# A change to a kernel

A Trainium2 kernel in Tile. Each change is traced through the code before it is run; then its result is given, and at the end why.

## The kernel

This version passes the check below. Parts that the changes do not touch are left out, as marked.

~~~python
from contextlib import ExitStack
import numpy as np
import concourse.bass as bass
import concourse.tile as tile
from concourse import mybir
from concourse._compat import with_exitstack
F32 = mybir.dt.float32
I32 = mybir.dt.int32
BF16 = mybir.dt.bfloat16
AF = mybir.ActivationFunctionType
ALU = mybir.AluOpType
AX = mybir.AxisListType
P = 128
B, S, D = 32, 128, 128
BB = 4
TB = BB * S
NB = B // BB
SB = 4
NS = NB // SB
NT = B * S // P
H = 512
NC = H // P
E0, EF, E1 = 4, 8, 8
NHEAD = S // 3
NPROP = S - 2 * NHEAD
ORDER = np.r_[0:NHEAD, 2 * NHEAD : S, NHEAD : 2 * NHEAD]
NO_WRIST = (0, NHEAD + NPROP)
NO_HEAD = (NHEAD, S)
SEEN = ((0, S), NO_WRIST, NO_HEAD, (0, S))
NSEEN = float(NHEAD + NPROP)
NSLOT = 2 * B + E0
NPAIR = NSLOT // 2
PAIR = (("w1", H), ("w2", NC * D), ("mask", S), ("eb1", NC), ("eb2", 1))
COLS = (
    ("sb1", NC), ("sb2", 1), ("b1", NC), ("b2", 1),
    ("gate_w", 3 * E0), ("cond", B), ("time_w", 2 * E0), ("wr", 32), ("r1x", 32), ("r1t", E1),
    ("u1", 32), ("u2", NC * 32),
    ("slot", NSLOT), ("odd", B // 2), ("earlier", B), ("batch", 1),
)
COLS32 = (("v1", H), ("v2", D))
ROWS = (("gate_b", E0), ("time_b", 2 * E0), ("rbias", E1))
def columns(cols):
    out, at = {}, 0
    for name, n in cols:
        out[name] = slice(at, at + n)
        at += n
    return out, at
AT, NCOLS = columns(COLS)
AT32, NCOLS32 = columns(COLS32)
ATROW, NROW = columns(ROWS)
ATP, NPCOLS = columns(PAIR)
# ... lines 52 to 55 left out
):
    nc = tc.nc
    V = nc.vector
    cpool = ctx.enter_context(tc.tile_pool(name="const", bufs=1))
    wpool = ctx.enter_context(tc.tile_pool(name="weights", bufs=1))
    apool = ctx.enter_context(tc.tile_pool(name="acts", bufs=1))
    work = ctx.enter_context(tc.tile_pool(name="work", bufs=2))
    dram = ctx.enter_context(tc.tile_pool(name="dram", bufs=1, space=bass.MemoryType.DRAM))
    psum = ctx.enter_context(tc.tile_pool(name="psum", bufs=1, space=bass.MemoryType.PSUM))
    def mm_tile(name):
        return psum.tile([P, TB], F32, tag="mm", name=name, bufs=6)
    def y_tile(name):
        return psum.tile([P, TB], F32, tag="y", name=name, bufs=2)
    def const(shape, name, dtype=F32):
        return cpool.tile(shape, dtype, tag=name, name=name)
    par = const([P, NCOLS], "par")
    par32 = const([P, NCOLS32], "par32")
    rows = const([P, NROW], "rows")
    sw1_t = wpool.tile([P, H], F32, tag="sw1", name="sw1_t")
    sw2_t = wpool.tile([P, NC, D], F32, tag="sw2", name="sw2_t")
    wg_t = wpool.tile([P, EF, H], F32, tag="wg", name="wg_t")
    wu_t = wpool.tile([P, EF, H], F32, tag="wu", name="wu_t")
    wd_t = wpool.tile([P, EF, NC, D], F32, tag="wd", name="wd_t")
    xall = apool.tile([P, NB * TB], F32, tag="x", name="xall")
    c0all = apool.tile([P, NB * TB], F32, tag="c", name="c0all")
    xT = [xall[:, b * TB : (b + 1) * TB] for b in range(NB)]
    c0T = [c0all[:, b * TB : (b + 1) * TB] for b in range(NB)]
    ident = const([P, P], "ident")
    nc.scalar.dma_start(out=sw1_t, in_=sw1)
    nc.sync.dma_start(out=xT[0], in_=x[0])
    nc.scalar.dma_start(out=par, in_=packed)
    nc.sync.dma_start(out=xT[1], in_=x[1])
    nc.sync.dma_start(out=sw2_t, in_=sw2.rearrange("(c p) d -> p c d", p=P))
    for blk in range(2, NB):
        nc.sync.dma_start(out=xT[blk], in_=x[blk])
    nc.sync.dma_start(out=rows, in_=row.partition_broadcast(P))
    nc.sync.dma_start(out=ident, in_=eye)
# ... lines 93 to 98 left out
    downs_t = [work.tile([P, TB], F32, tag="fin", name=f"downs{i}", bufs=4) for i in range(3)]
    for to, w in zip(downs_t, (s_w2, r_w2[: E1 // 2], r_w2[E1 // 2 :])):
        n = w.shape[0]
        nc.sync.dma_start(out=to.rearrange("p (e f) -> p e f", e=n), in_=w.rearrange("e d f -> d e f"))
    def col(name, i=0, n=1):
        return par[:, AT[name].start + i : AT[name].start + i + n]
    ones = const([B, P], "ones")
    nc.gpsimd.memset(ones, 1.0)
    zero = const([P, D // 2], "zero", BF16)
    nc.gpsimd.memset(zero, 0.0)
    tri = const([P, E1, E1], "tri")
    nc.gpsimd.memset(tri, 0.0)
    for e in range(1, E1):
        nc.gpsimd.memset(tri[:, e, :e], 1.0)
    def batches(t):
        return t.rearrange("p (b t) -> p b t", b=BB)
    def top2(scores, n, T, E, tag):
        shape = [n, T, E, E]
        gt = work.tile(shape, F32, tag=f"gt{tag}", name=f"gt{tag}", bufs=1)
        eq = work.tile(shape, F32, tag=f"eq{tag}", name=f"eq{tag}", bufs=1)
        others = scores.unsqueeze(2).to_broadcast(shape)
        own = scores.unsqueeze(3).to_broadcast(shape)
        before = tri[:n, :E, :E].unsqueeze(1).to_broadcast(shape)
        V.tensor_tensor(gt, others, own, ALU.is_gt)
        V.tensor_tensor(eq, others, own, ALU.is_equal)
        V.tensor_tensor(eq, eq, before, ALU.mult)
        V.tensor_tensor(gt, gt, eq, ALU.add)
        rank = work.tile([n, T, E], F32, tag=f"rank{tag}", name=f"rank{tag}")
        V.tensor_reduce(rank, gt, AX.X, ALU.add)
        mask = work.tile([n, T, E], F32, tag=f"mask{tag}", name=f"mask{tag}")
        V.tensor_scalar(mask, rank, 1.5, None, ALU.is_lt)
        return mask
    def pipelined(units, up, down, after=None):
        held = up(*units[0])
        for i, unit in enumerate(units):
            nxt = up(*units[i + 1]) if i + 1 < len(units) else None
            down(*unit, held)
            if after is not None:
                after(*unit)
            held = nxt
# ... lines 139 to 141 left out
    full, hp, wp, head, prop, wrist = (const([P, B], n) for n in ("full", "hp", "wp", "hd", "pr", "wr"))
    def sums(blk):
        xb = batches(xT[blk])
        at = slice(blk * BB, (blk + 1) * BB)
        lo = 0
        for to, n in ((head, NHEAD), (prop, NPROP), (wrist, NHEAD)):
            V.tensor_reduce(to[:, at], xb[:, :, lo : lo + n], AX.X, ALU.add)
            lo += n
    between = {}
    def before(*point):
        for do in between.pop(point, ()):
            do()
    def by_columns(ps, w, x, n):
        for at in range(0, P, n):
            own = slice(at, at + n)
            nc.tensor.matmul(ps[own, :], lhsT=w[:, own], rhs=x, start=True, stop=True)
    fold = const([P, 4 + E1, 32], "fold")
    def fold_down():
        ps = mm_tile("fold_ps")
        downs = [t[:, i * P : (i + 1) * P] for t in downs_t for i in range(4)]
        for k, w in enumerate(downs):
            nc.tensor.matmul(ps[:, 32 * k : 32 * (k + 1)], lhsT=w, rhs=par[:, AT["u1"]], start=True, stop=True)
        flat = fold.rearrange("p k r -> p (k r)")
        V.tensor_scalar(flat[:, : 4 * 32], ps[:, : 4 * 32], 0.125, None, ALU.mult)
        V.tensor_scalar(flat[:, 4 * 32 :], ps[:, 4 * 32 : 12 * 32], 0.25, None, ALU.mult)
    def hidden(ps, h, rhs, w, bias, unit):
        for c in range(NC):
            before("up", *unit, c)
            nc.tensor.matmul(ps[c], lhsT=w[:, c * P : (c + 1) * P], rhs=rhs, start=True, stop=True)
            nc.scalar.activation(h[:, c, :], ps[c], AF.Gelu_apprx_tanh, bias=bias[:, c : c + 1])
    def project(w, h, n, name, unit=()):
        y = y_tile(name)
        for c in range(NC):
            before("down", *unit, c)
            nc.tensor.matmul(y[:, :n], lhsT=w[:, c, :], rhs=h[:, c, :n], start=(c == 0), stop=(c == NC - 1))
        return y
    FIRST = NB - 3
    def shared_up(blk):
        h = work.tile([P, NC, TB], F32, tag="h", name=f"hs0_{blk}", bufs=3)
        ps = [mm_tile(f"us_{blk}_{c}") for c in range(NC)]
        hidden(ps, h, xT[blk], sw1_t, col("sb1", 0, NC), ("s", blk))
        if blk < 2:
            for b in range(4 * blk, 4 * blk + 4):
                sums(b)
        return h
    def shared_down(blk, h):
        y = project(sw2_t, h, TB, f"ys_{blk}", ("s", blk))
        if blk >= FIRST:
            V.scalar_tensor_tensor(c0T[blk], y, col("sb2"), c0T[blk], ALU.add, ALU.add)
        else:
            V.tensor_scalar(c0T[blk], y, col("sb2"), None, ALU.add)
    gl = const([B, 1, E0], "gl")
    gl2 = gl.rearrange("p o e -> p (o e)")
    tsb = const([B, E1], "tsb")
    def cond_gates():
        V.tensor_tensor(hp, head, prop, ALU.add)
        V.tensor_tensor(wp, wrist, prop, ALU.add)
        V.tensor_tensor(full, hp, wrist, ALU.add)
        V.tensor_scalar(full, full, 1.0 / S, None, ALU.mult)
        V.tensor_scalar(hp, hp, 1.0 / NSEEN, None, ALU.mult)
        V.tensor_scalar(wp, wp, 1.0 / NSEEN, None, ALU.mult)
        gps = mm_tile("gate_ps")
        for i, agg in enumerate((full, hp, wp)):
            nc.tensor.matmul(
                gps[:B, :E0], lhsT=agg, rhs=col("gate_w", i * E0, E0), start=(i == 0), stop=(i == 2)
            )
        mps = mm_tile("mod_ps")
        nc.tensor.matmul(mps[:B, : 2 * E0], lhsT=sT, rhs=col("time_w", 0, 2 * E0), start=True, stop=True)
        tps = mm_tile("t_ps")
        nc.tensor.matmul(tps[:B, :E1], lhsT=cT, rhs=col("r1t", 0, E1), start=True, stop=True)
        V.tensor_copy(tsb, tps[:B, :E1])
        mod = const([B, 2 * E0], "mod")
        stat = const([B, 4], "stat")
        V.tensor_tensor(gl2, gps[:B, :E0], rows[:B, ATROW["gate_b"]], ALU.add)
        V.tensor_tensor(mod, mps[:B, : 2 * E0], rows[:B, ATROW["time_b"]], ALU.add)
        V.tensor_scalar(mod[:, :E0], mod[:, :E0], 1.0, None, ALU.add)
        V.tensor_tensor(gl2, gl2, mod[:, :E0], ALU.mult)
        V.tensor_tensor(gl2, gl2, mod[:, E0:], ALU.add)
        V.tensor_reduce(stat[:, 0:1], gl2, AX.X, ALU.max)
        V.tensor_scalar(gl2, gl2, stat[:, 0:1], None, ALU.subtract)
        nc.scalar.activation(gl2, gl2, AF.Exp)
        V.tensor_reduce(stat[:, 1:2], gl2, AX.X, ALU.add)
        V.reciprocal(stat[:, 2:3], stat[:, 1:2])
        V.tensor_scalar(gl2, gl2, stat[:, 2:3], None, ALU.mult)
        chosen = top2(gl, B, 1, E0, "c")
        V.tensor_tensor(gl, gl, chosen, ALU.mult)
        V.tensor_reduce(stat[:, 3:4], gl2, AX.X, ALU.add)
        V.tensor_scalar(stat[:, 3:4], stat[:, 3:4], 1e-08, None, ALU.add)
        V.reciprocal(stat[:, 2:3], stat[:, 3:4])
        V.tensor_scalar(gl2, gl2, stat[:, 2:3], None, ALU.mult)
        held["chosen"] = chosen.rearrange("p o e -> p (o e)")
    gate_of = const([P, NSLOT], "gate_of")
    batch_at = const([1, NSLOT], "batch_at", I32)
    expert_at = const([1, NPAIR + 2], "expert_at", I32)
    slot_sums = const([B, 2 * NSLOT + NPAIR], "slot_sums")
    def schedule():
        chosen = held["chosen"]
        ps = mm_tile("order_ps")
        earlier = par[:B, AT["earlier"]]
        nc.tensor.matmul(ps[:B, :E0], lhsT=earlier, rhs=chosen, start=True, stop=True)
        nc.tensor.matmul(ps[:B, E0 : 2 * E0], lhsT=ones[:, :B], rhs=chosen, start=True, stop=True)
        n = const([B, 2 * E0], "n")
        pos = const([B, E0], "pos")
        odd = const([B, E0, B // 2], "odd")
        V.tensor_copy(n, ps[:B, : 2 * E0])
        total = n[:, E0:]
        shape = [B, E0, B // 2]
        V.tensor_tensor(
            odd, total.unsqueeze(2).to_broadcast(shape),
            par[:B, AT["odd"]].unsqueeze(1).to_broadcast(shape), ALU.is_equal,
        )
        V.tensor_reduce(pos, odd, AX.X, ALU.add)
        V.tensor_tensor(total, total, pos, ALU.add)
        shape = [B, E0, E0]
        off = const(shape, "off")
        V.tensor_tensor(off, tri[:B, :E0, :E0], total.unsqueeze(1).to_broadcast(shape), ALU.mult)
        V.tensor_reduce(pos, off, AX.X, ALU.add)
        V.tensor_tensor(pos, pos, n[:, :E0], ALU.add)
        shape = [B, E0, NSLOT]
        at = work.tile(shape, F32, tag="gtr", name="at", bufs=1)
        part = work.tile(shape, F32, tag="eqr", name="part", bufs=1)
        sums = slot_sums
        V.tensor_tensor(
            at, pos.unsqueeze(2).to_broadcast(shape),
            par[:B, AT["slot"]].unsqueeze(1).to_broadcast(shape), ALU.is_equal,
        )
        V.tensor_tensor(at, at, chosen.unsqueeze(2).to_broadcast(shape), ALU.mult)
        V.tensor_tensor(part, at, gl2.unsqueeze(2).to_broadcast(shape), ALU.mult)
        V.tensor_reduce(sums[:, :NSLOT], part.rearrange("p e s -> p s e"), AX.X, ALU.add)
        V.tensor_reduce(sums[:, NSLOT : 2 * NSLOT], at.rearrange("p e s -> p s e"), AX.X, ALU.add)
        V.tensor_scalar(
            sums[:, NSLOT : 2 * NSLOT], sums[:, NSLOT : 2 * NSLOT], par[:B, AT["batch"]], None, ALU.mult
        )
        first = at.rearrange("p e (q t) -> p e t q", t=2)[:, :, 0, :]
        pairs = sums[:, 2 * NSLOT :]
        V.tensor_scalar(pairs, first[:, 1, :], float(P), None, ALU.mult)
        for e in range(2, E0):
            V.scalar_tensor_tensor(pairs, first[:, e, :], float(e * P), pairs, ALU.mult, ALU.add)
    def spread_slots():
        ps = mm_tile("slots_ps")
        n = slot_sums.shape[-1]
        nc.tensor.matmul(ps[:, :n], lhsT=ones, rhs=slot_sums, start=True, stop=True)
        V.tensor_copy(batch_at, ps[:1, NSLOT : 2 * NSLOT])
        V.tensor_copy(expert_at[:, :NPAIR], ps[:1, 2 * NSLOT : n])
        V.tensor_copy(expert_at[:, NPAIR:], ps[:1, n - 2 : n])
        V.tensor_copy(gate_of, ps[:, :NSLOT])
        for q in range(NW - 1):
            fetch(q)
        for q in range(AHEAD):
            gather(q)
    tl = const([P, B, E1], "tl")
    def spread_times():
        diag = const([B, B, E1], "diag")
        V.tensor_tensor(
            diag, tsb.unsqueeze(1).to_broadcast([B, B, E1]),
            ident[:B, :B].unsqueeze(2).to_broadcast([B, B, E1]), ALU.mult,
        )
        ps = mm_tile("tl_ps")
        n = B * E1
        nc.tensor.matmul(ps[:, :n], lhsT=ones, rhs=diag.rearrange("p a b -> p (a b)"), start=True, stop=True)
        V.tensor_copy(tl.rearrange("p a b -> p (a b)"), ps[:, :n])
    def registers(of, i, engine, top):
        return nc.values_load_multi_w_load_instructions(
            of[:, i : i + 4], engines=[engine], min_val=0, max_val=top,
            skip_runtime_bounds_check_because="sums of 0/1 times constants, within bounds by construction",
        )[1]
    weights, slots, batch = {}, {}, {}
    def fetch(q):
        if q % 4 == 0:
            batch["e"] = registers(expert_at, q, mybir.EngineType.SP, (E0 - 1) * P)
        w = wpool.tile([P, NPCOLS], F32, tag=f"w{q % NW}", name=f"w_{q}")
        nc.sync.dma_start(out=w, in_=experts[bass.ds(batch["e"][q % 4], P), :])
        weights[q] = w
    def gather(q):
        if q % 2 == 0:
            regs = registers(batch_at, 2 * q, mybir.EngineType.DVE, (B - 1) * S)
            batch[q], batch[q + 1] = regs[:2], regs[2:]
        x = work.tile([P, 2, S], F32, tag="bc", name=f"x_{q}", bufs=4)
        for i, at in enumerate(batch[q]):
            V.tensor_copy(x[:, i, :], xall[:, bass.ds(at, S)])
        slots[q] = x
    NW = 4
    AHEAD = 2
    def pair_up(q):
        if q + NW - 1 < NPAIR:
            fetch(q + NW - 1)
        if q + AHEAD < NPAIR:
            gather(q + AHEAD)
        w, x = weights[q], slots.pop(q)
        h = work.tile([P, NC, 2 * S], F32, tag="h", name=f"h0_{q}", bufs=3)
        ps = [mm_tile(f"u_{q}_{c}")[:, : 2 * S] for c in range(NC)]
        hidden(ps, h, x.rearrange("p s t -> p (s t)"), w[:, ATP["w1"]], w[:, ATP["eb1"]], ("p", q))
        return h
    def pair_down(q, h):
        w = weights.pop(q)
        y = project(w[:, ATP["w2"]].rearrange("p (c d) -> p c d", c=NC), h, 2 * S, f"y0_{q}")
        t = work.tile([P, 2, S], F32, tag="tmp", name=f"t0_{q}", bufs=3)
        V.scalar_tensor_tensor(
            t, y[:, : 2 * S].rearrange("p (s t) -> p s t", s=2), w[:, ATP["eb2"]],
            w[:, ATP["mask"]].unsqueeze(1).to_broadcast([P, 2, S]), ALU.add, ALU.mult,
        )
        for i, at in enumerate(batch.pop(q)):
            acc = c0all[:, bass.ds(at, S)]
            s = 2 * q + i
            V.scalar_tensor_tensor(acc, t[:, i, :], gate_of[:, s : s + 1], acc, ALU.mult, ALU.add)
    lg = const([P, NT, 2 * EF], "lg")
    def logits_ahead(name, w, src, sb):
        ps = mm_tile(f"{name}_ps{sb}")
        for j in range(SB):
            nc.tensor.matmul(ps[32 * j : 32 * (j + 1), :], lhsT=w, rhs=src[SB * sb + j], start=True, stop=True)
        t = work.tile([P, TB], F32, tag="lgT", name=f"{name}T{sb}", bufs=1)
        V.tensor_copy(t, ps)
        held[name, sb] = t
    def logits(name, w, src, sb):
        if (name, sb) not in held:
            logits_ahead(name, w, src, sb)
        t = held.pop((name, sb))
        back = mm_tile(f"{name}_b{sb}")
        for b in range(BB):
            nc.tensor.transpose(back[:, b * P : (b + 1) * P], t[:, b * S : (b + 1) * S], ident)
        return back.rearrange("p (b j r) -> p j b r", b=BB, j=SB)
    def of_sb(t, sb):
        return t[:, sb * SB * BB : (sb + 1) * SB * BB, :]
    def split(t):
        return t.rearrange("p (j b) e -> p j b e", b=BB)
    def gates_to_dram(kind, sb):
        gates, name = held.pop((kind, sb)), f"{kind}g{sb}"
        ps = mm_tile(f"{name}_ps")
        nc.tensor.transpose(ps[:, :P], gates.rearrange("p e b -> p (e b)"), ident)
        t = work.tile([P, P], F32, tag="gsb", name=f"{name}_sb", bufs=1)
        V.tensor_copy(t, ps[:, :P])
        d = dram.tile([P, P], F32, tag=name, name=name)
        nc.sync.dma_start(out=d, in_=t)
        in_dram[kind, sb] = d.rearrange("(g k b) t -> k g (b t)", g=2, k=4)
    def ffn_logits(sb):
        l = of_sb(lg, sb)
        V.tensor_copy(split(l), logits("lg", par[:, AT["wr"]], c0T, sb)[:, :, :, : 2 * EF])
        n = SB * BB
        groups = l.rearrange("p t (g e) -> p (t g) e", g=2)
        mx = work.tile([P, 2 * n], F32, tag="mx", name=f"mx{sb}", bufs=1)
        V.tensor_reduce(mx, groups, AX.X, ALU.max)
        V.tensor_tensor(groups, groups, mx.unsqueeze(2).to_broadcast([P, 2 * n, EF]), ALU.subtract)
        V.tensor_scalar(l[:, :, EF:], l[:, :, EF:], 10.0, None, ALU.mult)
    def ffn_gates(sb):
        l = of_sb(lg, sb)
        n = SB * BB
        groups = l.rearrange("p t (g e) -> p (t g) e", g=2)
        shape = [P, 2 * n, EF]
        mx = work.tile([P, 2 * n], F32, tag="mx", name=f"sm{sb}", bufs=1)
        cw = work.tile([P, n, EF], F32, tag="cw", name=f"cw{sb}", bufs=1)
        cwT = work.tile([P, EF, n], F32, tag="cwT", name=f"cwT{sb}", bufs=1)
        nc.scalar.activation(l, l, AF.Exp)
        V.tensor_reduce(mx, groups, AX.X, ALU.add)
        V.reciprocal(mx, mx)
        V.tensor_tensor(groups, groups, mx.unsqueeze(2).to_broadcast(shape), ALU.mult)
        V.tensor_tensor(cw, l[:, :, :EF], l[:, :, EF:], ALU.mult)
        V.tensor_reduce(mx[:, :n], cw, AX.X, ALU.add)
        V.tensor_scalar(mx[:, :n], mx[:, :n], 1e-09, None, ALU.add)
        V.reciprocal(mx[:, :n], mx[:, :n])
        V.tensor_tensor(
            cwT.rearrange("p e b -> p b e"), cw, mx[:, :n].unsqueeze(2).to_broadcast([P, n, EF]), ALU.mult
        )
        held["f", sb] = cwT
    def fetch_rows(blk):
        sb, j = divmod(blk, SB)
        t = work.tile([P, 2, TB], F32, tag="gT", name=f"fgT{blk}")
        for k in range(4):
            nc.sync.dma_start(
                out=t[32 * k : 32 * k + 1, :, :], in_=in_dram["f", sb][k : k + 1, :, j * TB : (j + 1) * TB]
            )
        return t
    held, in_dram, fgates = {}, {}, {}
    def first_rows():
        gates_to_dram("f", 0)
        fgates[0] = fetch_rows(0)
    between.update({
        ("up", "s", 2, 2): [cond_gates],
        ("up", "s", 3, 0): [schedule],
        ("down", "s", 2, 3): [spread_slots],
        ("down", "s", 3, 1): [spread_times],
        ("down", "s", FIRST, 2): [fold_down],
        ("up", "s", FIRST + 1, 2): [lambda: logits_ahead("lg", par[:, AT["wr"]], c0T, 0)],
        ("down", "s", FIRST, 0): [lambda: ffn_logits(0)],
        ("down", "s", FIRST, 3): [lambda: ffn_gates(0)],
        ("down", "s", FIRST + 1, 0): [first_rows],
    })
    L0 = {"s": (shared_up, shared_down), "p": (pair_up, pair_down)}
    units = [("s", b) for b in range(FIRST)] + [("p", q) for q in range(NPAIR)]
    units += [("s", b) for b in range(FIRST, NB)]
    for b in range(FIRST, NB):
        nc.gpsimd.memset(c0T[b], 0.0)
    pipelined(units, lambda k, i: L0[k][0](i), lambda k, i, h: L0[k][1](i, h))
    def spread(row, name):
        bc = work.tile([P, TB], F32, tag="bc", name=name, bufs=4)
        nc.gpsimd.partition_broadcast(bc, row)
        return bc
    def glu(ps_gate, ps_up, h, name):
        s = work.tile([P, TB], F32, tag="sg", name=name, bufs=4)
        nc.scalar.activation(s, ps_gate, AF.Silu)
        V.tensor_tensor(h, s, ps_up, ALU.mult)
    l1 = const([P, NT, E1], "l1")
    HALF = TB // 2
    a_sums = [wpool.tile([P, EF, 2, D // 2], F32, tag=f"w{i}", name=f"a_sum{i}") for i in range(3)]
    upper = slice(D // 2, D)
    lower = slice(0, D // 2)
    def a_quarters(e):
        w = wd_t[:, e]
        a11, a12, a21, a22 = (w[:, k, m] for m in (lower, upper) for k in (slice(0, 2), slice(2, 4)))
        s1, s2, s4 = (t[:, e] for t in a_sums)
        return a11, a12, a21, a22, s1, s2, s4
    def a_prepare(e):
        a11, a12, a21, a22, s1, s2, s4 = a_quarters(e)
        V.tensor_tensor(s1, a21, a22, ALU.add)
        V.tensor_tensor(s2, s1, a11, ALU.subtract)
        V.tensor_tensor(s4, a12, s2, ALU.subtract)
        V.tensor_tensor(a21, a11, a21, ALU.subtract)
    ffn_units = [(b, e) for b in range(NB) for e in range(EF)]
    gated, bcast, sums_of = {}, {}, {}
    def gate_ahead(i):
        if i < len(ffn_units):
            blk, e = ffn_units[i]
            g, k = divmod(e, 4)
            bcast[i] = spread(fgates[blk][32 * k : 32 * k + 1, g, :], f"fg_{blk}_{e}")
    def input_ahead(i):
        if i < len(ffn_units):
            blk, e = ffn_units[i]
            t = work.tile([P, TB], F32, tag="tmp", name=f"cg_{blk}_{e}", bufs=3)
            V.tensor_tensor(t, c0T[blk], bcast.pop(i), ALU.mult)
            gated[blk, e] = t
    def ffn_up(blk, e):
# ... lines 472 to 474 left out
        h = work.tile([P, NC, TB], F32, tag="h", name=f"hf_{blk}_{e}", bufs=3)
# ... lines 476 to 483 left out
        t = work.tile([P, 3, 2, HALF], F32, tag="bsum", name=f"t_{blk}_{e}", bufs=2)
# ... lines 485 to 506 left out
        def add(y, half, n, w, h, c, last):
            nc.tensor.matmul(
                y[half, n], lhsT=w[:, c, :], rhs=h[:, c, :], start=False, stop=(e == EF - 1 and last)
            )
        for y, n, low, up in ((ya, m0, (a11, b11), (s3, t3)), (ya, m1, (s2, t2), (a22, t4)), (yb, m0, (s1, t1), (s4, b22))):
# ... lines 512 to 518 left out
    def ffn_out(blk):
# ... lines 520 to 522 left out
        a = work.tile([P, TB], F32, tag="fin", name=f"ya_sb{blk}", bufs=4)
        b = work.tile([P, TB], F32, tag="fin", name=f"yb_sb{blk}", bufs=4)
        t = work.tile([P, TB], F32, tag="fin", name=f"yt_sb{blk}", bufs=4)
# ... lines 526 to 528 left out
        def common():
            V.tensor_tensor(a[lower, m1], a[lower, m1], a[lower, m0], ALU.add)
            V.tensor_tensor(b[lower, m0], b[lower, m0], a[lower, m1], ALU.add)
            nc.scalar.copy(t[upper, m0], a[lower, m1])
            nc.scalar.copy(t[upper, m1], b[lower, m0])
        def low():
            V.tensor_tensor(t[lower, m0], t[lower, m0], b[lower, m0], ALU.add)
            V.tensor_tensor(t[lower, m1], t[lower, m1], b[lower, m1], ALU.add)
            V.tensor_tensor(t[lower, m1], t[lower, m1], a[lower, m0], ALU.add)
            V.tensor_tensor(x[lower, m0], x[lower, m0], t[lower, m1], ALU.add)
            V.tensor_tensor(x[lower, m1], x[lower, m1], t[lower, m0], ALU.add)
        def high():
            V.tensor_tensor(a[upper, m1], a[upper, m0], a[upper, m1], ALU.subtract)
            V.tensor_tensor(t[upper, m0], t[upper, m0], a[upper, m1], ALU.add)
            V.tensor_tensor(t[upper, m1], t[upper, m1], a[upper, m0], ALU.add)
            V.tensor_tensor(x[upper, :], x[upper, :], t[upper, :], ALU.add)
        rest.extend([common, low, high])
    rest = []
    def l1_scores(sb):
        at = split(of_sb(l1, sb))
        V.tensor_tensor(at, logits("l1", par[:, AT["r1x"]], xT, sb)[:, :, :, :E1], split(of_sb(tl, sb)), ALU.add)
        nc.scalar.activation(of_sb(l1, sb), of_sb(l1, sb), AF.Sigmoid)
    def after_ffn(blk, e):
# ... lines 552 to 554 left out
        if (blk, e) == (0, 5):
            gates_to_dram("f", 1)
        if e == 4 and blk + 1 < NB:
            fgates[blk + 1] = fetch_rows(blk + 1)
        if (blk, e) == (SB, 4):
# ... lines 560 to 564 left out
    def route(sb):
        n = SB * BB
        s = of_sb(l1, sb)
        shape = [P, n, E1]
        sel = work.tile(shape, F32, tag="sel", name=f"sel{sb}", bufs=1)
        V.tensor_tensor(
            sel, s, rows[:, ATROW["rbias"]].unsqueeze(1).to_broadcast(shape), ALU.add
        )
        mask = top2(sel, P, n, E1, "r")
        d = work.tile([P, 4, n], F32, tag="den", name=f"den{sb}", bufs=1)
        g1 = work.tile([P, E1, n], F32, tag="cwT", name=f"g1_{sb}", bufs=1)
        V.tensor_tensor(sel, s, mask, ALU.mult)
        V.tensor_reduce(d[:, 0, :], sel, AX.X, ALU.add)
        V.tensor_scalar(d[:, 1, :], d[:, 0, :], 1e-09, None, ALU.is_gt)
        V.tensor_scalar(d[:, 2, :], d[:, 0, :], 1e-09, None, ALU.add)
        V.reciprocal(d[:, 2, :], d[:, 2, :])
        V.tensor_tensor(d[:, 2, :], d[:, 2, :], d[:, 1, :], ALU.mult)
        V.tensor_scalar(d[:, 3, :], d[:, 1, :], -0.5, 0.5, ALU.mult, ALU.add)
        V.tensor_tensor(sel, sel, d[:, 2, :].unsqueeze(2).to_broadcast(shape), ALU.mult)
        V.tensor_tensor(mask, mask, d[:, 3, :].unsqueeze(2).to_broadcast(shape), ALU.mult)
        V.tensor_tensor(g1.rearrange("p e b -> p b e"), sel, mask, ALU.add)
        held["r", sb] = g1
    sws_t = [wpool.tile([P, 2, 2, P], F32, tag=f"sw{i + 1}", name=f"sws{i}") for i in range(2)]
    rw1_t = wpool.tile([P, E1, P], F32, tag="w3", name="rw1_t")
    for to, w in zip(sws_t, (s_w1, s_w3)):
        nc.sync.dma_start(out=to.rearrange("p e c f -> p e (c f)"), in_=w.rearrange("e d f -> d e f"))
    nc.sync.dma_start(out=rw1_t, in_=r_w1.rearrange("e d f -> d e f"))
    x1T = xT
    gate_ahead(0)
    gate_ahead(1)
# ... lines 595 to 599 left out
    def into(y, w, h, first, last):
        for j in range(SB):
            nc.tensor.matmul(y[32 * j : 32 * (j + 1), :], lhsT=w, rhs=h[:, j, :], start=first, stop=last)
    def sh_up(sb, k):
        e, c = divmod(k, 2)
        h = work.tile([P, SB, TB], F32, tag="h", name=f"hs_{sb}_{k}", bufs=3)
        for j in range(SB):
            x = x1T[SB * sb + j]
            g, u = mm_tile(f"g1_{sb}_{k}_{j}"), mm_tile(f"u1_{sb}_{k}_{j}")
            by_columns(g, sws_t[0][:, e, c, :], x, 32)
            by_columns(u, sws_t[1][:, e, c, :], x, 32)
            glu(g, u, h[:, j, :], f"s1_{sb}_{k}_{j}")
        return h
    def sh_down(sb, k, h):
        into(low_p[sb], fold[:, k, :], h, k == 0, False)
    grows = [
        wpool.tile([P, 2, SB * TB], F32, tag=tag, name=f"grows{sb}") for sb, tag in enumerate(("wg", "wu"))
    ]
    def gate_rows(sb):
        for k in range(4):
            nc.sync.dma_start(out=grows[sb][32 * k : 32 * k + 1, :, :], in_=in_dram["r", sb][k : k + 1, :, :])
    def r_up(sb, e):
        h = work.tile([P, SB, TB], F32, tag="h", name=f"hr_{sb}_{e}", bufs=3)
        g, k = divmod(e, 4)
        for j in range(SB):
            gate = spread(grows[sb][32 * k : 32 * k + 1, g, j * TB : (j + 1) * TB], f"rg_{sb}_{e}_{j}")
            ps = mm_tile(f"ur_{sb}_{e}_{j}")
            by_columns(ps, rw1_t[:, e, :], x1T[SB * sb + j], 32)
            a = work.tile([P, TB], F32, tag="sg", name=f"ar_{sb}_{e}_{j}", bufs=4)
            nc.scalar.activation(a, ps, AF.Gelu)
            V.tensor_tensor(h[:, j, :], a, gate, ALU.mult)
        return h
    def r_down(sb, e, h):
        into(low_p[sb], fold[:, 2 * 2 + e, :], h, False, e == E1 - 1)
    def low_in(sb):
        t = work.tile([P, TB], F32, tag="pT", name=f"pT{sb}", bufs=1)
        V.tensor_copy(t, low_p[sb])
        held["p", sb] = t
    def low_up(sb, c):
        h = work.tile([P, SB, TB], F32, tag="h", name=f"hl_{sb}_{c}", bufs=3)
        at = AT32["v1"].start + c * P
        for j in range(SB):
            ps = mm_tile(f"ul_{sb}_{c}_{j}")
            own = slice(32 * j, 32 * (j + 1))
            nc.tensor.matmul(ps, lhsT=par32[own, at : at + P], rhs=held["p", sb][own, :], start=True, stop=True)
            nc.scalar.activation(h[:, j, :], ps, AF.Gelu_apprx_tanh, bias=col("b1", c))
        return h
    def low_down(sb, c, h):
        if c == 0:
            held["q", sb] = y_tile(f"q_ps{sb}")
        into(held["q", sb], col("u2", c * 32, 32), h, c == 0, c == NC - 1)
    def low_out(sb):
        q = work.tile([P, TB], F32, tag="lgT", name=f"qT{sb}", bufs=1)
        V.tensor_copy(q, held["q", sb])
        for j in range(SB):
            ps = mm_tile(f"o_ps{sb}_{j}")
            own = slice(32 * j, 32 * (j + 1))
            nc.tensor.matmul(ps, lhsT=par32[own, AT32["v2"]], rhs=q[own, :], start=True, stop=True)
            t = work.tile([P, TB], F32, tag="fin", name=f"fin{sb}_{j}", bufs=4)
            V.scalar_tensor_tensor(t, ps, col("b2"), x1T[SB * sb + j], ALU.add, ALU.add)
            queue = nc.sync if j % 2 == 0 else nc.scalar
            queue.dma_start(out=out[SB * sb + j], in_=t)
    STAGES = {"s": (sh_up, sh_down), "r": (r_up, r_down), "l": (low_up, low_down)}
    units = [("s", sb, k) for sb in range(NS) for k in range(4)]
# ... lines 664 to 669 left out
    def after(kind, sb, i):
# ... lines 671 to 675 left out
        if (kind, sb, i) == ("s", 1, 0):
            gates_to_dram("r", 1)
            gate_rows(1)
        if kind == "r" and i == E1 - 1:
            low_in(sb)
        if (kind, sb, i) == ("l", 0, NC - 1):
            low_out(0)
    def unit_up(kind, *at):
        return STAGES[kind][0](*at)
    def unit_down(kind, *at):
        STAGES[kind][1](*at)
    pipelined(units, unit_up, unit_down, after)
    low_out(1)
def kernel(**inputs):
    import concourse.bacc as bacc
    from concourse.bass_utils import run_bass_kernel_spmd
    a = {k: np.asarray(v) for k, v in inputs.items()}
    def by_partition(v):
        return v.reshape(-1, P).T
    def to_32(v):
        return np.pad(v, ((0, 0), (0, 32 - v.shape[1])))
    r_t = a["L1_cond_W_router"].T
    parts = {
        "sb1": by_partition(a["L0_cond_sb1"]),
        "sb2": by_partition(a["L0_cond_sb2"]),
        "b1": by_partition(a["L1_ffn_b1"]),
        "b2": by_partition(a["L1_ffn_b2"]),
        "gate_w": a["L0_cond_gate_w"].reshape(3, P, E0).transpose(1, 0, 2).reshape(P, 3 * E0),
        "cond": a["cond_1024"].T,
        "time_w": a["L0_cond_time_w"],
        "wr": to_32(np.concatenate([a["L0_ffn_w_router"], a["L0_ffn_w_gating"]], axis=1)),
        "r1x": to_32(r_t[:D]),
        "r1t": r_t[D:],
        "u1": a["L1_ffn_U1"],
        "u2": a["L1_ffn_U2"].reshape(NC, P, 32).transpose(1, 0, 2).reshape(P, NC * 32),
    }
    f = np.float32
    parts["slot"] = np.tile(np.arange(NSLOT, dtype=f), (P, 1))
    parts["odd"] = np.tile(np.arange(1, B, 2, dtype=f), (P, 1))
    parts["earlier"] = np.pad(np.triu(np.ones((B, B), f), 1), ((0, P - B), (0, 0)))
    parts["batch"] = np.arange(P, dtype=f)[:, None] * S
    mask = np.zeros((E0, 1, S), f)
    for e, (lo, hi) in enumerate(SEEN):
        mask[e, :, lo:hi] = 1.0
    pair = {
        "w1": a["L0_cond_ew1"],
        "w2": a["L0_cond_ew2"].reshape(E0, NC, P, D).transpose(0, 2, 1, 3).reshape(E0, P, NC * D),
        "mask": np.broadcast_to(mask, (E0, P, S)),
        "eb1": a["L0_cond_eb1"].reshape(E0, NC, P).transpose(0, 2, 1),
        "eb2": a["L0_cond_eb2"][:, :, None],
    }
    parts32 = {"v1": a["L1_ffn_V1"], "v2": a["L1_ffn_V2"]}
    partsrow = {
        "gate_b": a["L0_cond_gate_b"],
        "time_b": a["L0_cond_time_b"],
        "rbias": a["L1_cond_router_bias"],
    }
    ins = {
        "x": a["x"][:, ORDER].reshape(NB, BB, S, D).transpose(0, 3, 1, 2).reshape(NB, D, TB),
        "packed": np.concatenate([parts[n] for n, _ in COLS], axis=1),
        "packed32": np.concatenate([parts32[n] for n, _ in COLS32], axis=1),
        "row": np.concatenate([partsrow[n] for n, _ in ROWS]),
        "eye": np.eye(P, dtype=np.float32),
        "experts": np.concatenate([pair[n] for n, _ in PAIR], axis=2).reshape(E0 * P, NPCOLS),
        "sw1": a["L0_cond_sw1"],
        "sw2": a["L0_cond_sw2"],
# ... lines 742 to 752 left out
    for name, v in ins.items():
        v = np.ascontiguousarray(v)
        arrays[f"in_{name}"] = v
        args.append(
            nc.dram_tensor(f"in_{name}", v.shape, mybir.dt.from_np(v.dtype), kind="ExternalInput").ap()
        )
    args.append(nc.dram_tensor("out_0", (NB, D, TB), F32, kind="ExternalOutput").ap())
# ... lines 760 to 765 left out
~~~

## The check

Each version is built for the chip and then run in the instruction-level simulator with its race detector on. The run must end, and the outputs must be finite and agree with the reference within bounds. A version can fail by a data race, a semaphore race, a deadlock, NaN or inf, wrong values, a read of memory that it has not written, or a refusal by the build. The simulator fills memory that was never written with NaN and refuses most reads of bytes that still belong to an earlier tile. Tile gives a tile its slot at its first write; tiles of one tag take their slots in the order in which the code first writes them, while other ready work may be reordered; a deadlock over slots is found when the kernel is built.

## Change 1, to the kernel above

~~~diff
--- before.py
+++ after.py
@@ -26,11 +26,13 @@
 ORDER = np.r_[0:NHEAD, 2 * NHEAD : S, NHEAD : 2 * NHEAD]
 NO_WRIST = (0, NHEAD + NPROP)
 NO_HEAD = (NHEAD, S)
-SEEN = ((0, S), NO_WRIST, NO_HEAD, (0, S))
-NSEEN = float(NHEAD + NPROP)
-NSLOT = 2 * B + E0
+EXPERTS = (0, 3, 1, 2)
+SEEN = ((0, S), (0, S), NO_WRIST, NO_HEAD)
+NFULL = 2
+NSEEN = NHEAD + NPROP
+NSLOT = 2 * B + E0 + 2
 NPAIR = NSLOT // 2
-PAIR = (("w1", H), ("w2", NC * D), ("mask", S), ("eb1", NC), ("eb2", 1))
+PAIR = (("w1", H), ("w2", NC * D), ("eb1", NC), ("eb2", 1))
 COLS = (
     ("sb1", NC), ("sb2", 1), ("b1", NC), ("b2", 1),
     ("gate_w", 3 * E0), ("cond", B), ("time_w", 2 * E0), ("wr", 32), ("r1x", 32), ("r1t", E1),
@@ -76,8 +78,8 @@
     wg_t = wpool.tile([P, EF, H], F32, tag="wg", name="wg_t")
     wu_t = wpool.tile([P, EF, H], F32, tag="wu", name="wu_t")
     wd_t = wpool.tile([P, EF, NC, D], F32, tag="wd", name="wd_t")
-    xall = apool.tile([P, NB * TB], F32, tag="x", name="xall")
-    c0all = apool.tile([P, NB * TB], F32, tag="c", name="c0all")
+    xall = apool.tile([P, NB * TB + NHEAD], F32, tag="x", name="xall")
+    c0all = apool.tile([P, NB * TB + NHEAD], F32, tag="c", name="c0all")
     xT = [xall[:, b * TB : (b + 1) * TB] for b in range(NB)]
     c0T = [c0all[:, b * TB : (b + 1) * TB] for b in range(NB)]
     ident = const([P, P], "ident")
@@ -110,9 +112,15 @@
     nc.gpsimd.memset(tri, 0.0)
     for e in range(1, E1):
         nc.gpsimd.memset(tri[:, e, :e], 1.0)
+    tri0 = const([P, E0, E0], "tri0")
+    nc.gpsimd.memset(tri0, 0.0)
+    for e in range(E0):
+        for j in range(E0):
+            if EXPERTS[j] < EXPERTS[e]:
+                nc.gpsimd.memset(tri0[:, e, j : j + 1], 1.0)
     def batches(t):
         return t.rearrange("p (b t) -> p b t", b=BB)
-    def top2(scores, n, T, E, tag):
+    def top2(scores, n, T, E, tag, tri):
         shape = [n, T, E, E]
         gt = work.tile(shape, F32, tag=f"gt{tag}", name=f"gt{tag}", bufs=1)
         eq = work.tile(shape, F32, tag=f"eq{tag}", name=f"eq{tag}", bufs=1)
@@ -164,28 +172,23 @@
         flat = fold.rearrange("p k r -> p (k r)")
         V.tensor_scalar(flat[:, : 4 * 32], ps[:, : 4 * 32], 0.125, None, ALU.mult)
         V.tensor_scalar(flat[:, 4 * 32 :], ps[:, 4 * 32 : 12 * 32], 0.25, None, ALU.mult)
-    def hidden(ps, h, rhs, w, bias, unit):
-        for c in range(NC):
-            before("up", *unit, c)
-            nc.tensor.matmul(ps[c], lhsT=w[:, c * P : (c + 1) * P], rhs=rhs, start=True, stop=True)
-            nc.scalar.activation(h[:, c, :], ps[c], AF.Gelu_apprx_tanh, bias=bias[:, c : c + 1])
-    def project(w, h, n, name, unit=()):
-        y = y_tile(name)
-        for c in range(NC):
-            before("down", *unit, c)
-            nc.tensor.matmul(y[:, :n], lhsT=w[:, c, :], rhs=h[:, c, :n], start=(c == 0), stop=(c == NC - 1))
-        return y
     FIRST = NB - 3
     def shared_up(blk):
         h = work.tile([P, NC, TB], F32, tag="h", name=f"hs0_{blk}", bufs=3)
         ps = [mm_tile(f"us_{blk}_{c}") for c in range(NC)]
-        hidden(ps, h, xT[blk], sw1_t, col("sb1", 0, NC), ("s", blk))
+        for c in range(NC):
+            before("up", "s", blk, c)
+            nc.tensor.matmul(ps[c], lhsT=sw1_t[:, c * P : (c + 1) * P], rhs=xT[blk], start=True, stop=True)
+            nc.scalar.activation(h[:, c, :], ps[c], AF.Gelu_apprx_tanh, bias=col("sb1", c))
         if blk < 2:
             for b in range(4 * blk, 4 * blk + 4):
                 sums(b)
         return h
     def shared_down(blk, h):
-        y = project(sw2_t, h, TB, f"ys_{blk}", ("s", blk))
+        y = y_tile(f"ys_{blk}")
+        for c in range(NC):
+            before("down", "s", blk, c)
+            nc.tensor.matmul(y, lhsT=sw2_t[:, c, :], rhs=h[:, c, :], start=(c == 0), stop=(c == NC - 1))
         if blk >= FIRST:
             V.scalar_tensor_tensor(c0T[blk], y, col("sb2"), c0T[blk], ALU.add, ALU.add)
         else:
@@ -198,8 +201,8 @@
         V.tensor_tensor(wp, wrist, prop, ALU.add)
         V.tensor_tensor(full, hp, wrist, ALU.add)
         V.tensor_scalar(full, full, 1.0 / S, None, ALU.mult)
-        V.tensor_scalar(hp, hp, 1.0 / NSEEN, None, ALU.mult)
-        V.tensor_scalar(wp, wp, 1.0 / NSEEN, None, ALU.mult)
+        V.tensor_scalar(hp, hp, 1.0 / float(NSEEN), None, ALU.mult)
+        V.tensor_scalar(wp, wp, 1.0 / float(NSEEN), None, ALU.mult)
         gps = mm_tile("gate_ps")
         for i, agg in enumerate((full, hp, wp)):
             nc.tensor.matmul(
@@ -223,7 +226,7 @@
         V.tensor_reduce(stat[:, 1:2], gl2, AX.X, ALU.add)
         V.reciprocal(stat[:, 2:3], stat[:, 1:2])
         V.tensor_scalar(gl2, gl2, stat[:, 2:3], None, ALU.mult)
-        chosen = top2(gl, B, 1, E0, "c")
+        chosen = top2(gl, B, 1, E0, "c", tri0)
         V.tensor_tensor(gl, gl, chosen, ALU.mult)
         V.tensor_reduce(stat[:, 3:4], gl2, AX.X, ALU.add)
         V.tensor_scalar(stat[:, 3:4], stat[:, 3:4], 1e-08, None, ALU.add)
@@ -232,8 +235,10 @@
         held["chosen"] = chosen.rearrange("p o e -> p (o e)")
     gate_of = const([P, NSLOT], "gate_of")
     batch_at = const([1, NSLOT], "batch_at", I32)
-    expert_at = const([1, NPAIR + 2], "expert_at", I32)
-    slot_sums = const([B, 2 * NSLOT + NPAIR], "slot_sums")
+    expert_at = const([1, NPAIR + 1], "expert_at", I32)
+    n_full = const([1, 1], "n_full", I32)
+    nc.gpsimd.memset(expert_at, 0)
+    slot_sums = const([B, 2 * NSLOT + NPAIR + 1], "slot_sums")
     def schedule():
         chosen = held["chosen"]
         ps = mm_tile("order_ps")
@@ -252,6 +257,7 @@
         )
         V.tensor_reduce(pos, odd, AX.X, ALU.add)
         V.tensor_tensor(total, total, pos, ALU.add)
+        V.tensor_scalar(total[:, NFULL - 1 : NFULL], total[:, NFULL - 1 : NFULL], 2.0, None, ALU.add)
         shape = [B, E0, E0]
         off = const(shape, "off")
         V.tensor_tensor(off, tri[:B, :E0, :E0], total.unsqueeze(1).to_broadcast(shape), ALU.mult)
@@ -269,29 +275,32 @@
         V.tensor_tensor(part, at, gl2.unsqueeze(2).to_broadcast(shape), ALU.mult)
         V.tensor_reduce(sums[:, :NSLOT], part.rearrange("p e s -> p s e"), AX.X, ALU.add)
         V.tensor_reduce(sums[:, NSLOT : 2 * NSLOT], at.rearrange("p e s -> p s e"), AX.X, ALU.add)
-        V.tensor_scalar(
-            sums[:, NSLOT : 2 * NSLOT], sums[:, NSLOT : 2 * NSLOT], par[:B, AT["batch"]], None, ALU.mult
-        )
+        starts = sums[:, NSLOT : 2 * NSLOT]
+        V.tensor_scalar(starts, starts, par[:B, AT["batch"]], None, ALU.mult)
+        V.scalar_tensor_tensor(starts, at[:, E0 - 1, :], float(NO_HEAD[0]), starts, ALU.mult, ALU.add)
         first = at.rearrange("p e (q t) -> p e t q", t=2)[:, :, 0, :]
-        pairs = sums[:, 2 * NSLOT :]
+        pairs = sums[:, 2 * NSLOT : 2 * NSLOT + NPAIR]
         V.tensor_scalar(pairs, first[:, 1, :], float(P), None, ALU.mult)
         for e in range(2, E0):
             V.scalar_tensor_tensor(pairs, first[:, e, :], float(e * P), pairs, ALU.mult, ALU.add)
+        V.tensor_reduce(sums[:, 2 * NSLOT + NPAIR :], total[:, :NFULL], AX.X, ALU.add)
     def spread_slots():
         ps = mm_tile("slots_ps")
         n = slot_sums.shape[-1]
         nc.tensor.matmul(ps[:, :n], lhsT=ones, rhs=slot_sums, start=True, stop=True)
         V.tensor_copy(batch_at, ps[:1, NSLOT : 2 * NSLOT])
-        V.tensor_copy(expert_at[:, :NPAIR], ps[:1, 2 * NSLOT : n])
-        V.tensor_copy(expert_at[:, NPAIR:], ps[:1, n - 2 : n])
+        V.tensor_copy(expert_at[:, :NPAIR], ps[:1, 2 * NSLOT : 2 * NSLOT + NPAIR])
+        V.tensor_scalar(n_full, ps[:1, n - 1 : n], 0.5 / B, None, ALU.mult)
         V.tensor_copy(gate_of, ps[:, :NSLOT])
+        E = mybir.EngineType
+        batch["full"] = registers(n_full, 0, (E.PE, E.Activation, E.DVE), NPAIR, 1)[0]
         for q in range(NW - 1):
             fetch(q)
         for q in range(AHEAD):
             gather(q)
     tl = const([P, B, E1], "tl")
     def spread_times():
-        diag = const([B, B, E1], "diag")
+        diag = work.tile([B, B, E1], F32, tag="pT", name="diag", bufs=1)
         V.tensor_tensor(
             diag, tsb.unsqueeze(1).to_broadcast([B, B, E1]),
             ident[:B, :B].unsqueeze(2).to_broadcast([B, B, E1]), ALU.mult,
@@ -300,21 +309,22 @@
         n = B * E1
         nc.tensor.matmul(ps[:, :n], lhsT=ones, rhs=diag.rearrange("p a b -> p (a b)"), start=True, stop=True)
         V.tensor_copy(tl.rearrange("p a b -> p (a b)"), ps[:, :n])
-    def registers(of, i, engine, top):
+    def registers(of, i, engines, top, n=4):
         return nc.values_load_multi_w_load_instructions(
-            of[:, i : i + 4], engines=[engine], min_val=0, max_val=top,
+            of[:, i : i + n], engines=engines, min_val=0, max_val=top,
             skip_runtime_bounds_check_because="sums of 0/1 times constants, within bounds by construction",
         )[1]
     weights, slots, batch = {}, {}, {}
     def fetch(q):
         if q % 4 == 0:
-            batch["e"] = registers(expert_at, q, mybir.EngineType.SP, (E0 - 1) * P)
+            batch["e"] = registers(expert_at, q, [mybir.EngineType.SP], (E0 - 1) * P)
         w = wpool.tile([P, NPCOLS], F32, tag=f"w{q % NW}", name=f"w_{q}")
         nc.sync.dma_start(out=w, in_=experts[bass.ds(batch["e"][q % 4], P), :])
         weights[q] = w
     def gather(q):
         if q % 2 == 0:
-            regs = registers(batch_at, 2 * q, mybir.EngineType.DVE, (B - 1) * S)
+            n = min(4, NSLOT - 2 * q)
+            regs = registers(batch_at, 2 * q, [mybir.EngineType.DVE], (B - 1) * S + NO_HEAD[0], n)
             batch[q], batch[q + 1] = regs[:2], regs[2:]
         x = work.tile([P, 2, S], F32, tag="bc", name=f"x_{q}", bufs=4)
         for i, at in enumerate(batch[q]):
@@ -322,28 +332,62 @@
         slots[q] = x
     NW = 4
     AHEAD = 2
-    def pair_up(q):
+    def pair_loads(q):
         if q + NW - 1 < NPAIR:
             fetch(q + NW - 1)
         if q + AHEAD < NPAIR:
             gather(q + AHEAD)
-        w, x = weights[q], slots.pop(q)
-        h = work.tile([P, NC, 2 * S], F32, tag="h", name=f"h0_{q}", bufs=3)
-        ps = [mm_tile(f"u_{q}_{c}")[:, : 2 * S] for c in range(NC)]
-        hidden(ps, h, x.rearrange("p s t -> p (s t)"), w[:, ATP["w1"]], w[:, ATP["eb1"]], ("p", q))
-        return h
-    def pair_down(q, h):
-        w = weights.pop(q)
-        y = project(w[:, ATP["w2"]].rearrange("p (c d) -> p c d", c=NC), h, 2 * S, f"y0_{q}")
-        t = work.tile([P, 2, S], F32, tag="tmp", name=f"t0_{q}", bufs=3)
-        V.scalar_tensor_tensor(
-            t, y[:, : 2 * S].rearrange("p (s t) -> p s t", s=2), w[:, ATP["eb2"]],
-            w[:, ATP["mask"]].unsqueeze(1).to_broadcast([P, 2, S]), ALU.add, ALU.mult,
-        )
-        for i, at in enumerate(batch.pop(q)):
-            acc = c0all[:, bass.ds(at, S)]
+        h = work.tile([P, NC, 2, S], F32, tag="h", name=f"h0_{q}", bufs=3)
+        ps = [mm_tile(f"u_{q}_{c}")[:, : 2 * S].rearrange("p (s t) -> p s t", s=2) for c in range(NC)]
+        return h, ps, slots.pop(q)
+    def pair_up(q, ps, x, n):
+        for c in range(NC):
+            w = weights[q][:, ATP["w1"]][:, c * P : (c + 1) * P]
+            nc.tensor.matmul(ps[c][:, :, :n], lhsT=w, rhs=x[:, :, :n], start=True, stop=True)
+    def pair_act(q, ps, h, n):
+        bias = weights[q][:, ATP["eb1"]]
+        for c in range(NC):
+            nc.scalar.activation(h[:, c, :, :n], ps[c][:, :, :n], AF.Gelu_apprx_tanh, bias=bias[:, c : c + 1])
+    def pair_sums(q):
+        y = y_tile(f"y0_{q}")[:, : 2 * S].rearrange("p (s t) -> p s t", s=2)
+        return y, work.tile([P, 2, S], F32, tag="tmp", name=f"t0_{q}", bufs=3)
+    def pair_down(q, y, t, h, n):
+        w = weights[q]
+        for c in range(NC):
+            nc.tensor.matmul(
+                y[:, :, :n], lhsT=w[:, ATP["w2"]][:, c * D : (c + 1) * D], rhs=h[:, c, :, :n],
+                start=(c == 0), stop=(c == NC - 1),
+            )
+        V.tensor_scalar(t[:, :, :n], y[:, :, :n], w[:, ATP["eb2"]], None, ALU.add)
+        for i, at in enumerate(batch[q]):
+            acc = c0all[:, bass.ds(at, n)]
             s = 2 * q + i
-            V.scalar_tensor_tensor(acc, t[:, i, :], gate_of[:, s : s + 1], acc, ALU.mult, ALU.add)
+            V.scalar_tensor_tensor(acc, t[:, i, :n], gate_of[:, s : s + 1], acc, ALU.mult, ALU.add)
+    def all_pairs(h_shared, last_shared, next_up):
+        h, ps, x = pair_loads(0)
+        pair_up(0, ps, x, S)
+        pair_act(0, ps, h, S)
+        shared_down(last_shared, h_shared)
+        for q in range(1, NPAIR):
+            h_next, ps, x = pair_loads(q)
+            y, t = pair_sums(q - 1)
+            def step(n):
+                pair_up(q, ps, x, n)
+                pair_down(q - 1, y, t, h, n)
+                pair_act(q, ps, h_next, n)
+            with tc.If(batch["full"] > q) as cond:
+                step(S)
+            with cond.Else():
+                step(NSEEN)
+            h = h_next
+        nxt = shared_up(next_up)
+        q = NPAIR - 1
+        y, t = pair_sums(q)
+        with tc.If(batch["full"] > q) as cond:
+            pair_down(q, y, t, h, S)
+        with cond.Else():
+            pair_down(q, y, t, h, NSEEN)
+        return nxt
     lg = const([P, NT, 2 * EF], "lg")
     def logits_ahead(name, w, src, sb):
         ps = mm_tile(f"{name}_ps{sb}")
@@ -425,12 +469,19 @@
         ("down", "s", FIRST, 3): [lambda: ffn_gates(0)],
         ("down", "s", FIRST + 1, 0): [first_rows],
     })
-    L0 = {"s": (shared_up, shared_down), "p": (pair_up, pair_down)}
-    units = [("s", b) for b in range(FIRST)] + [("p", q) for q in range(NPAIR)]
-    units += [("s", b) for b in range(FIRST, NB)]
-    for b in range(FIRST, NB):
-        nc.gpsimd.memset(c0T[b], 0.0)
-    pipelined(units, lambda k, i: L0[k][0](i), lambda k, i, h: L0[k][1](i, h))
+    nc.gpsimd.memset(c0all[:, FIRST * TB :], 0.0)
+    nc.gpsimd.memset(xall[:, NB * TB :], 0.0)
+    h = shared_up(0)
+    for b in range(1, FIRST):
+        nxt = shared_up(b)
+        shared_down(b - 1, h)
+        h = nxt
+    h = all_pairs(h, FIRST - 1, FIRST)
+    for b in range(FIRST + 1, NB):
+        nxt = shared_up(b)
+        shared_down(b - 1, h)
+        h = nxt
+    shared_down(NB - 1, h)
     def spread(row, name):
         bc = work.tile([P, TB], F32, tag="bc", name=name, bufs=4)
         nc.gpsimd.partition_broadcast(bc, row)
@@ -570,7 +621,7 @@
         V.tensor_tensor(
             sel, s, rows[:, ATROW["rbias"]].unsqueeze(1).to_broadcast(shape), ALU.add
         )
-        mask = top2(sel, P, n, E1, "r")
+        mask = top2(sel, P, n, E1, "r", tri)
         d = work.tile([P, 4, n], F32, tag="den", name=f"den{sb}", bufs=1)
         g1 = work.tile([P, E1, n], F32, tag="cwT", name=f"g1_{sb}", bufs=1)
         V.tensor_tensor(sel, s, mask, ALU.mult)
@@ -695,14 +746,15 @@
     def to_32(v):
         return np.pad(v, ((0, 0), (0, 32 - v.shape[1])))
     r_t = a["L1_cond_W_router"].T
+    order = list(EXPERTS)
     parts = {
         "sb1": by_partition(a["L0_cond_sb1"]),
         "sb2": by_partition(a["L0_cond_sb2"]),
         "b1": by_partition(a["L1_ffn_b1"]),
         "b2": by_partition(a["L1_ffn_b2"]),
-        "gate_w": a["L0_cond_gate_w"].reshape(3, P, E0).transpose(1, 0, 2).reshape(P, 3 * E0),
+        "gate_w": a["L0_cond_gate_w"].reshape(3, P, E0)[:, :, order].transpose(1, 0, 2).reshape(P, 3 * E0),
         "cond": a["cond_1024"].T,
-        "time_w": a["L0_cond_time_w"],
+        "time_w": a["L0_cond_time_w"].reshape(P, 2, E0)[:, :, order].reshape(P, 2 * E0),
         "wr": to_32(np.concatenate([a["L0_ffn_w_router"], a["L0_ffn_w_gating"]], axis=1)),
         "r1x": to_32(r_t[:D]),
         "r1t": r_t[D:],
@@ -714,20 +766,16 @@
     parts["odd"] = np.tile(np.arange(1, B, 2, dtype=f), (P, 1))
     parts["earlier"] = np.pad(np.triu(np.ones((B, B), f), 1), ((0, P - B), (0, 0)))
     parts["batch"] = np.arange(P, dtype=f)[:, None] * S
-    mask = np.zeros((E0, 1, S), f)
-    for e, (lo, hi) in enumerate(SEEN):
-        mask[e, :, lo:hi] = 1.0
     pair = {
-        "w1": a["L0_cond_ew1"],
-        "w2": a["L0_cond_ew2"].reshape(E0, NC, P, D).transpose(0, 2, 1, 3).reshape(E0, P, NC * D),
-        "mask": np.broadcast_to(mask, (E0, P, S)),
-        "eb1": a["L0_cond_eb1"].reshape(E0, NC, P).transpose(0, 2, 1),
-        "eb2": a["L0_cond_eb2"][:, :, None],
+        "w1": a["L0_cond_ew1"][order],
+        "w2": a["L0_cond_ew2"][order].reshape(E0, NC, P, D).transpose(0, 2, 1, 3).reshape(E0, P, NC * D),
+        "eb1": a["L0_cond_eb1"][order].reshape(E0, NC, P).transpose(0, 2, 1),
+        "eb2": a["L0_cond_eb2"][order][:, :, None],
     }
     parts32 = {"v1": a["L1_ffn_V1"], "v2": a["L1_ffn_V2"]}
     partsrow = {
-        "gate_b": a["L0_cond_gate_b"],
-        "time_b": a["L0_cond_time_b"],
+        "gate_b": a["L0_cond_gate_b"][order],
+        "time_b": a["L0_cond_time_b"].reshape(2, E0)[:, order].reshape(2 * E0),
         "rbias": a["L1_cond_router_bias"],
     }
     ins = {
~~~

### Trace

1. Hunks in order.
- Constants: `EXPERTS = (0,3,1,2)`, NSLOT 68→70, NPAIR 34→35, NSEEN = 86 as an int, "mask" dropped from PAIR.
- `xall`, `c0all` grow by NHEAD = 42 columns.
- New const `tri0`; `top2` takes `tri` as an argument.
- `hidden`/`project` inlined into the shared path.
- `expert_at` is [1,36] with a GpSimd memset; new I32 `n_full`; `slot_sums` is 176 wide.
- `schedule`: `total[:,1]` += 2, the last expert's starts += 42, new reduce into the last column.
- `spread_slots`: `n_full` written from PSUM, loaded to registers on PE, ACT, DVE.
- `diag` moves from const to work tag "pT".
- `registers`, `gather`: count n, bound 31·128+42.
- Pair functions split; `all_pairs` with `tc.If`/`Else` over tags "h", "mm", "y", "tmp".
- Driver loop rewritten, two memsets; `route` passes `tri`; host permutes experts.

2. Constants. S//3 = 42, NPROP = 44, NO_WRIST = (0,86), NO_HEAD = (42,128), both 86 wide. The old SEEN had experts 0 and 3 full, 1 no-wrist, 2 no-head. Positions (0,3,1,2) give full, full, no-wrist, no-head, matching the new SEEN. The host permutes gate_w, time_w (both halves), gate_b, time_b, w1, w2, eb1, eb2 by the same `order`. `tri0[:, e, j] = 1` where `EXPERTS[j] < EXPERTS[e]` keeps the tie-break in original numbering. The memsets overlap the zeroing memset, and each Q7 core writes only its own partitions in both.

3. Slots. Let padded totals be T0..T3, each even, with sum at most 64+4. After the +2, the offsets are 0, T0, T0+T1+2 and T0+T1+2+T2. The last slot is at most 69, below NSLOT = 70. `off` uses `tri[:B,:E0,:E0]`, prefix by position, which is right for positions. The last column holds T0+T1+2 on each of 32 rows. The ones-matmul gives 32·(T0+T1+2), and ×0.5/32 gives F = (T0+T1)/2+1, an exact integer. Pairs 0..F−2 are full experts, pair F−1 is empty, pairs from F on are masked experts. The matmul width 176 fits a bank.

4. Does one condition serve both `pair_up(q)` and `pair_down(q-1)`? Take T0+T1 = 32, so F = 17.
- q=16: F > 16, n=128. Up of the empty pair 16, down of full pair 15 at 128: right.
- q=17: Else, n=86. Up of masked pair 17 at 86; down of pair 16 at 86, with h written at 128, gate 0.
- q=18: down of masked pair 17 at 86, with h written at 86.
The width never rises with q, so down(q−1) never reads wider than act(q−1) wrote. At F=1, pair 0 is the empty pair: up at S, down at 86 when q=1. The tail: F > 34 chooses S exactly when act(34) used S; pair 34 is then empty. A masked pair is never accumulated at 128, since down(q−1) at S needs q−1 ≤ F−2.

5. Empty slots. `batch_at` is 0 and `gate_of` is 0. An empty pair has expert offset 0; an odd pad shares its pair's expert. `t` is finite and 0·t is added to c0all columns 0.., already written by `shared_down(0)`. No NaN enters.

6. Dynamic ranges. `gather` copies `xall[:, bass.ds(at, S)]` with at ≤ 3968+42 = 4010, ending at 4138 = 4096+42, the new width. The tail is written by `memset(xall[:, NB*TB:], 0.0)` ahead of the shared loop. `acc` at 4010+86 = 4096 stays inside; the declared bound with n=S reaches 4138, also inside. `memset(c0all[:, FIRST*TB:])` covers blocks 5–7 and the tail. Blocks 0–4 are written by `shared_down` up to `shared_down(last_shared)`, which precedes the first `pair_down`.

7. Register loads. `fetch(32)` reads `expert_at[32:36]`; column 35 comes from the memset, and the DVE copy writes 0..34. `gather(34)`: n = min(4, 70−68) = 2, `batch[34]` gets two, `batch[35]` is empty and unused. `n_full` is written before its load in `spread_slots`, called at ("down","s",2,3), ahead of `all_pairs`. The branches use PE, ACT and DVE only, the three engines loaded.

8. Weight slots, NW=4. `pair_loads(q)` calls `fetch(q+3)`, tag `w{(q+3)%4}` = `w{(q-1)%4}`, bufs=1. When is `w_{q-1}` last read?
- Old order: up(q+1) fetched w_{q+4} and was traced before down(q), which reads w_q in the same tag. That passed because the scheduler could hold the DMA until down(q) released the slot.
- New order, q=1: `pair_loads(1)` issues fetch(4) into tag w0, while `pair_down(0)` reads `weights[0]` inside the If traced afterwards. The If is scheduled as a discrete unit, and instructions outside it do not interleave with it. The DMA for w_4 needs the slot of w_0, whose release depends on readers inside the If.

9. Can the DMA slide past the If? It is traced before the block. Tile reorders ready work, but the If starts new control flow: perhaps the code before it is one stretch, and the branches are others. If the stretch before the If must be complete on SP's stream, fetch(4) waits on the release of w_0, which comes from `pair_down(0)` inside the branch. SP has no instructions in the branch and no register for the condition. At run time SP could therefore block on a semaphore while PE, ACT and DVE run the branch, and nothing in branch q=1 reads w_4. The cycle closes only if the allocator must grant the slot within the stretch before the If, or the If joins all engines. The Trainium skill does not say. What the lines show is a tile outside an indivisible block whose first write precedes the block and needs a slot whose last reader is inside it.

10. The same test on the other tags. "bc", bufs=4: gather(q+2) is written with x_q, x_{q+1} live and x_{q−1} last read by the earlier `pair_up(q-1)`, so a slot is free. "h", bufs=3: h_{q−1} and h_q are live. "mm": 4 of 6 banks; "y": 1 of 2; "tmp": 1 of 3. These tiles are first written inside both branches. Only the weight tags have no spare slot: w_{q−1}, w_q, w_{q+1}, w_{q+2} fill all four when fetch(q+3) is traced. For q=0, fetch(3) takes the free w3; the conflict starts at q=1 and recurs to q=31.

11. Remaining places. `diag` is 1 KiB in tag "pT" (2 KiB), read by its matmul long before `low_in`. The strided matmul operands [P,2,86] stay in one bank; `start=(c == 0)` clears the bits, and later chunks accumulate on the same columns. Space: the two tails add 336 bytes, `diag` leaves const, and dropping the mask shrinks one or more weight slots. `weights` and `batch` are no longer popped, harmless.

12. Weighing. The arithmetic, bounds and initialisation close in steps 3–7. The riskiest place is `fetch(q + NW - 1)` before an If whose body still reads the tile holding that slot. Since outside instructions cannot interleave with the block and the DMA is traced first, the likeliest first failure is a slot deadlock at q=1 found at build. A pass would follow if the DMA is deferred past the block.

Verdict before the run: it deadlocks (chance of passing: 35 in 100).

### Result

The version passed the check. It also gave the right result on a Trainium2 chip.

## Why change 1 passed

A near version read memory that it had not written, or went out of bounds:

~~~text
RuntimeError: Attempt to read data for psum tensor u_19_0_1213 (id: 126) accessed memory that's potentially conflicting with
  - u_17_2_1134 (line 68, id: 118)
~~~

From that version to this one (the hunks that bear on the fault; 6 others are left out):

~~~diff
--- before.py
+++ after.py
@@ -344,47 +345,47 @@
             w = weights[q][:, ATP["w1"]][:, c * P : (c + 1) * P]
             nc.tensor.matmul(ps[c][:, :, :n], lhsT=w, rhs=x[:, :, :n], start=True, stop=True)
-    def pair_act(q, ps, h):
+    def pair_act(q, ps, h, n):
         bias = weights[q][:, ATP["eb1"]]
         for c in range(NC):
-            nc.scalar.activation(h[:, c], ps[c], AF.Gelu_apprx_tanh, bias=bias[:, c : c + 1])
-    def pair_sum(q):
-        return y_tile(f"y0_{q}")[:, : 2 * S].rearrange("p (s t) -> p s t", s=2)
-    def pair_down(q, y, h, n):
-        w = weights[q][:, ATP["w2"]].rearrange("p (c d) -> p c d", c=NC)
+            nc.scalar.activation(h[:, c, :, :n], ps[c][:, :, :n], AF.Gelu_apprx_tanh, bias=bias[:, c : c + 1])
+    def pair_sums(q):
+        y = y_tile(f"y0_{q}")[:, : 2 * S].rearrange("p (s t) -> p s t", s=2)
+        return y, work.tile([P, 2, S], F32, tag="tmp", name=f"t0_{q}", bufs=3)
+    def pair_down(q, y, t, h, n):
+        w = weights[q]
         for c in range(NC):
             nc.tensor.matmul(
-                y[:, :, :n], lhsT=w[:, c, :], rhs=h[:, c, :, :n], start=(c == 0), stop=(c == NC - 1)
+                y[:, :, :n], lhsT=w[:, ATP["w2"]][:, c * D : (c + 1) * D], rhs=h[:, c, :, :n],
+                start=(c == 0), stop=(c == NC - 1),
             )
-    def pair_out(q, y):
-        w = weights.pop(q)
-        t = work.tile([P, 2, S], F32, tag="tmp", name=f"t0_{q}", bufs=3)
-        V.scalar_tensor_tensor(
-            t, y, w[:, ATP["eb2"]], w[:, ATP["mask"]].unsqueeze(1).to_broadcast([P, 2, S]), ALU.add, ALU.mult
-        )
-        for i, at in enumerate(batch.pop(q)):
-            acc = c0all[:, bass.ds(at, S)]
+        V.tensor_scalar(t[:, :, :n], y[:, :, :n], w[:, ATP["eb2"]], None, ALU.add)
+        for i, at in enumerate(batch[q]):
+            acc = c0all[:, bass.ds(at, n)]
             s = 2 * q + i
-            V.scalar_tensor_tensor(acc, t[:, i, :], gate_of[:, s : s + 1], acc, ALU.mult, ALU.add)
+            V.scalar_tensor_tensor(acc, t[:, i, :n], gate_of[:, s : s + 1], acc, ALU.mult, ALU.add)
     def all_pairs(h_shared, last_shared, next_up):
         h, ps, x = pair_loads(0)
         pair_up(0, ps, x, S)
-        pair_act(0, ps, h)
+        pair_act(0, ps, h, S)
         shared_down(last_shared, h_shared)
         for q in range(1, NPAIR):
             h_next, ps, x = pair_loads(q)
-            y = pair_sum(q - 1)
+            y, t = pair_sums(q - 1)
+            def step(n):
+                pair_up(q, ps, x, n)
+                pair_down(q - 1, y, t, h, n)
+                pair_act(q, ps, h_next, n)
             with tc.If(batch["full"] > q) as cond:
-                pair_up(q, ps, x, S)
-                pair_down(q - 1, y, h, S)
+                step(S)
             with cond.Else():
-                pair_up(q, ps, x, NSEEN)
-                pair_down(q - 1, y, h, NSEEN)
-            pair_act(q, ps, h_next)
-            pair_out(q - 1, y)
+                step(NSEEN)
             h = h_next
         nxt = shared_up(next_up)
-        y = pair_sum(NPAIR - 1)
-        pair_down(NPAIR - 1, y, h, S)
-        pair_out(NPAIR - 1, y)
+        q = NPAIR - 1
+        y, t = pair_sums(q)
+        with tc.If(batch["full"] > q) as cond:
+            pair_down(q, y, t, h, S)
+        with cond.Else():
+            pair_down(q, y, t, h, NSEEN)
         return nxt
     lg = const([P, NT, 2 * EF], "lg")
~~~

The change lets masked experts run on `NSEEN` = 86 columns instead of `S` = 128. It could most easily break where a reader is wider than the writer. The rule, from the code and the message: every read of `ps`, `h`, `y` and `t` stays inside the columns its producer wrote. `step(n)` passes one `n` to `pair_up`, `pair_down` and `pair_act`, and `pair_act` reads `ps[c][:, :, :n]`.

The near version called `pair_act(q, ps, h_next)` after the branches and read all of `ps[c]`. In the Else branch `pair_up(q, ps, x, NSEEN)` had written 86 of 128 columns per slot, so the other 42 still belonged to an earlier "mm" tile. The message names the pair: reading `u_19_0` met `u_17_2`, six "mm" tiles back with `bufs=6`. Pair 19 is likely the first narrow pair. The original kernel was safe because its matmul wrote all `2 * S` columns.

Across pairs, `batch["full"] > q` turns false once, so widths only fall. The `2.0` added to `total[:, NFULL - 1 : NFULL]` leaves an empty pair at the turn, whose narrow `pair_down` adds gate 0. The near version's mask values are not printed, so what its stale columns would do on a chip is not shown.

The trace in hindsight. Step 12 went wrong, and the verdict with it: "the likeliest first failure is a slot deadlock at q=1 found at build". Step 9 admitted the cycle closes "only if the allocator must grant the slot within the stretch before the If", then step 12 took that as likely with no line behind it. The printed code shows no cycle: the `tc.If` for q reads `weights[q]` and `weights[q - 1]`, while `fetch(q + NW - 1)` writes `w_{q+3}`, first read three blocks later. The passing kernel already traced this fetch ahead of the last reader of its tag, and a tile gets its slot at first write, so the DMA simply waits; the build found no deadlock. Step 4 had closed the real risk correctly. Step 10's "first written inside both branches" does not cover "bc", which `gather` writes outside them, nor pair 0's `h` and `ps`.

To carry over. When a branch narrows the columns a matmul writes into a rotating PSUM tile, check that every reader of that tile and of what derives from it uses the same or a smaller width. Forecast a slot deadlock only after naming what makes the release wait for the waiting write, for example an instruction in the releasing block that needs the waiting tile. Forecast a slot deadlock only after naming an instruction in the releasing block that needs the waiting tile.
